# A change to a kernel

A Trainium2 kernel in raw Bass. Each change is traced through the code before it is run; then its result is given, and at the end why.

## The inputs

The reference program's inputs, by name, type and shape:

~~~text
L0_attn_x: float32 [1, 2048, 256]
L0_attn_q_w: float32 [256, 256]
L0_attn_q_b: float32 [256]
L0_attn_k_w: float32 [256, 256]
L0_attn_k_b: float32 [256]
L0_attn_v_w: float32 [256, 256]
L0_attn_v_b: float32 [256]
L0_attn_o_w: float32 [256, 256]
L0_attn_o_b: float32 [256]
L0_ffn_gate_w: float32 [704, 256]
L0_ffn_up_w: float32 [704, 256]
L0_ffn_down_w: float32 [256, 704]
L0_ffn_gate_s: float32 [704]
L0_ffn_up_s: float32 [704]
L0_ffn_down_s: float32 [256]
L0_c: float32 [1, 256]
L0_wmod: float32 [256, 1536]
L1_attn_wq: float32 [256, 256]
L1_attn_bq: float32 [256]
L1_attn_wk: float32 [256, 256]
L1_attn_bk: float32 [256]
L1_attn_wv: float32 [256, 256]
L1_attn_bv: float32 [256]
L1_attn_wo: float32 [256, 256]
L1_attn_bo: float32 [256]
L1_ffn_gate_w: float32 [8, 256]
L1_ffn_shared_wg: float32 [352, 256]
L1_ffn_shared_wu: float32 [352, 256]
L1_ffn_shared_wd: float32 [256, 352]
L1_ffn_exp_wg: float32 [8, 176, 256]
L1_ffn_exp_wu: float32 [8, 176, 256]
L1_ffn_exp_wd: float32 [8, 256, 176]
L1_c: float32 [1, 256]
L1_wmod: float32 [256, 1536]
~~~

## The kernel

This version passes the check below. Parts that the changes do not touch are left out, as marked.

~~~python
import math
from contextlib import ExitStack
import numpy as np
import concourse.bass as bass
from concourse import mybir
F32 = mybir.dt.float32
F16 = mybir.dt.float16
BF16 = mybir.dt.bfloat16
I32 = mybir.dt.int32
U32 = mybir.dt.uint32
ALU = mybir.AluOpType
ACT = mybir.ActivationFunctionType
AX = mybir.AxisListType
P = 128
T = 2048
D = 256
KD = D // P
NT = T // P
CH = 512
NCH = T // CH
TPC = CH // P
H = 16
HD = D // H
HG = 4
NG = H // HG
HP = HG // 2
NU = NCH * NG
# ... lines 28 to 33 left out
KM = M0
KS = M0 + 2
BIG = 2048.0
# ... lines 37 to 39 left out
NE = 8
# ... lines 41 to 43 left out
FS = (F0, F1)
FH = (F0, 2 * FE)
FB = (0, NE * FE)
NC = tuple(-(-f // P) for f in FH)
NLAY = 2
# ... lines 49 to 51 left out
TILES = tuple((2 * (hi - lo) * P + NE * (P - 1)) // P for lo, hi in ROUTE)
TILE0 = (0, TILES[0])
NTILE = sum(TILES)
HF = FE // 2
# ... lines 56 to 63 left out
def steps_of(y, n):
    return TPC * (n // NG + 1) if CAUSAL[y] else NT
def first_step(y, n):
    return sum(steps_of(y, m) for m in range(n))
S0 = [0, first_step(0, NU), first_step(0, NU) + first_step(1, NU)]
def chunks_of(y, n):
    return n // NG + 1 if CAUSAL[y] else NCH
def pairs_of(y, n):
    return [("max", y, n, hp, r, q) for hp in range(HP) for r in range(TPC) for q in range(chunks_of(y, n))]
def placed_at(y, n):
    return max(first_step(y, n) - LEAD, first_step(y, n - 1) + 1)
def block_work(y, block):
    n, r, q = block[2], block[4], block[5]
    return 100 + 2 * ((r + 1) * P if CAUSAL[y] and q == n // NG else CH)
def step_work(y, n, k):
    return HG * (60 + CH - (max(0, k - TPC * (n // NG)) * P if CAUSAL[y] else 0))
# ... lines 80 to 86 stand in the diff
        rates = [(due[n] - target) * work[s] / sum(work[s:placed_at(y, n)]) for n in range(NU) if placed_at(y, n) > s]
        target += max(0.0, *rates) if len(rates) > 1 else max(0.0, rates[0])
        while queue:
            n, share = queue[0][2], block_work(y, queue[0])
            loaded = n < NG or s >= first_step(y, n - NG + 1) + 2
            if not (loaded and done + share // 2 <= target) and s + 1 < placed_at(y, n):
                break
            given[s].append(queue.pop(0))
# ... lines 95 to 111 stand in the diff
        return [("rt", 0, k - 16 + RT_PIECES)]
    if n == NU - 1 and k == 0:
        return [("px", 0), ("dp", 0, 0)]
    if n == NU - 1 and k < DP_PIECES:
        return [("dp", 0, k)]
    if n == NU - 1:
# ... lines 118 to 123 stand in the diff
    todo = [[b for b in pairs_of(y, n) if b not in done] for n in range(NU)]
    total = first_step(y, NU)
    first = 6 if todo[0] else 0
    out = todo[0] + [("mp", y, 0)] + todo[1][:2] + [("mt", y, 0), ("place", y, 0)] + todo[1][2:6] if todo[0] else []
    given, ready = spread_blocks(y, todo[1][first:] + [b for part in todo[2:] for b in part])
    for n in range(NU):
        steps = steps_of(y, n)
        for k in range(steps):
            s = first_step(y, n) + k
            work = given[s]
            first, second = ((len(work) + 1) // 2, len(work)) if len(work) < 3 else ((len(work) + 2) // 3, (2 * len(work) + 2) // 3)
            m, j = (n, k - 1) if k else (n - 1, steps_of(y, n - 1) - 1 if n else 0)
            out.append(("sc", y, s, n, k, 0))
            out += work[:first]
            if s:
                out.append(("pv", y, s - 1, m, j, 0))
            if n and n % NG == 0 and k in (3, 4, 5):
                out.append({3: ("oq", y, n // NG - 1), 4: ("sa", 2 * y + 1, n // NG - 1), 5: ("na", 2 * y + 1, n // NG - 1)}[k])
            out.append(("sc", y, s, n, k, 1))
            out += work[first:second]
            if s:
                out.append(("pv", y, s - 1, m, j, 1))
            if s and k == 0:
# ... lines 147 to 154 stand in the diff
                i = n // NG - 1
                if k == 2:
                    out.append(("bt", y, i))
                if k == 3:
                    out.append(("op", y, i))
                if k == 4:
                    out.append(("st", 2 * y + 1, i))
                if k == 5:
                    out.append(("nm", 2 * y + 1, i))
                if k == 6:
# ... lines 165 to 172 stand in the diff
    return out
def tail(y, k):
    i = NCH - 1
    return [[("ft", y, NU - 1)], [("bt", y, i)], [("oq", y, i), ("op", y, i)],
            [("st", 2 * y + 1, i)], [("nm", 2 * y + 1, i)], [("ln", 2 * y + 1, i)]][k]
def early_blocks():
    first = [b for n in range(HG) for b in pairs_of(1, n) if b[5] == 0]
    return first + [b for n in range(HG) for q in range(1, NCH - 1) for b in pairs_of(1, n) if b[5] == q]
# ... lines 181 to 184 left out
def ffn0_walk():
# ... lines 186 to 189 left out
    def blocks(count):
        for _ in range(count):
            ready = [b for b in early if b[5] < loaded[0]]
            if not ready:
                return
            early.remove(ready[0])
            out.append(ready[0])
            done.append(ready[0])
    for c in range(NC[0]):
# ... lines 199 to 209 left out
    for tc in range(1, NCH):
        p = tc - 1
        for c in range(NC[0]):
# ... lines 213 to 231 left out
            if c == 5:
                project_keys(p, 1)
                if tc < NCH - 1:
# ... lines 235 to 237 left out
    p = NCH - 1
# ... lines 239 to 256 left out
def ffn1_walk():
    out = []
    left = [("sx", 0, m) for m in range(16 - DP_PIECES, 24)]
    for m, (tc, c) in enumerate([(tc, c) for tc in range(2) for c in range(NC[1])]):
# ... lines 261 to 267 stand in the diff
    queue = [[("cb", *it)] + late.pop(0) for it in back] + late
    tiles = []
    first = [(2 * z + 2, ("dn", 1, 1, z)) for z in range(2)]
    first += [(5, ("lg", 1))] + [(6 + k, ("rt", 1, k)) for k in range(RT_PIECES)] + [(6 + RT_PIECES, ("px", 1))]
    first += [(6 + RT_PIECES + k, ("dp", 1, k)) for k in range(DP_PIECES)]
    first += [(6 + RT_PIECES + DP_PIECES + k, ("sx", 1, k)) for k in range(8)]
    for s in range(NTILE + 3):
        for lag, kind in enumerate(("tx", "gu", "th", "dw")):
            if 0 <= s - lag < NTILE:
                tiles.append((kind, s - lag))
            if kind == "tx" and s + XB < NTILE:
# ... lines 279 to 281 left out
        tiles += [it for at, it in first if at == s]
        if s == NTILE + 1:
            tiles += hidden_pair(1, 2, 0)
    rest = []
    for tc in range(2, NCH):
        for c in range(NC[1]):
# ... lines 288 to 291 left out
            if c == NC[1] - 1 and tc > 2:
                rest += down_halves(1, tc - 1)
    rest += [it for part in queue for it in part] + down_halves(1, NCH - 1)
# ... lines 295 to 304 left out
    for it in (("qk", 0, 2, 0), ("ql", 0, 2, 0), ("ln", 0, 3), ("lh", 0, 3), ("xb", 0, 3), ("qk", 0, 2, 1), ("ql", 0, 2, 1), ("keys", 0, 2), ("v", 0, 2)):
# ... lines 306 to 311 left out
    for it in items:
        if it[0] in ("dm", "dn") and it[3] == 0 and open_one and (open_one[1:3] == it[1:3] or open_one[1:] == (1, NCH - 1, NC[1] - 1)):
            out.append(("hh", *open_one[1:]))
            open_one = None
        if it[0] in ("qk", "hg") and open_one and open_one[1] == 0 and open_one[3] == NC[0] - 1:
# ... lines 317 to 326 left out
    for it in items:
# ... lines 328 to 331 left out
def stages():
    middle, done = ffn0_walk()
    middle = with_high_features(with_halves(middle))
    first, tiles, rest = ffn1_walk()
    first, tiles = with_high_features(with_halves(first)), with_halves(tiles)
# ... lines 337 to 345 left out
    if item[0] in ("tx", "gu", "th", "dw"):
# ... lines 347 to 352 left out
        return (0, 1) if item[0] in ("max", "ft", "bt", "oq") or item[0:2] == ("ln", 1) else (2, 3)
# ... lines 354 to 356 left out
def adaln_two_layers(nc, a):
    ctx = ExitStack()
    with ctx:
        def sb(name, shape, dt=F32):
            return ctx.enter_context(nc.sbuf_tensor(name, shape, dt))
        def sem(name):
            return ctx.enter_context(nc.semaphore(name))
        KW = H // 2 * T // 2
        x_sb = sb("x_sb", [P, NT, D])
        key_region = sb("key_region", [P, 2 * KW])
        v_region = sb("v_region", [P, NT * H * VW])
        row_region = sb("row_region", [P, 2 * NG * HP * CH // 2])
        probs = sb("probs", [P, 2, HG, CH])
        hT = sb("hT", [P, NCH, KD * CH])
# ... lines 371 to 378 left out
        b_v = sb("b_v", [P, D])
        b_o = sb("b_o", [P, D])
        out_sb = sb("out_sb", [P, CH])
        rden = sb("rden", [P, TPC, HG])
# ... lines 383 to 388 stand in the diff
        eye2 = sb("eye2", [P, 2, P], BF16)
        neg_m = sb("neg_m", [P, 2, P], BF16)
        neg_e = sb("neg_e", [P, 2, P], BF16)
        gab = sb("gab", [P, NLAY, 2 * D])
        modc = sb("modc", [P, NLAY, 8])
        stats = sb("stats", [P, TPC, 6])
        mv = sb("mv", [P, 2, TPC, 2])
        rstd = sb("rstd", [P, 2, TPC])
# ... lines 397 to 401 left out
        gate_s = sb("gate_s", [P, NC[0]])
        up_s = sb("up_s", [P, NC[0]])
        down_s = sb("down_s", [P, D])
        gate_w = sb("gate_w", [P, KD, NE])
        gate_w16 = sb("gate_w16", [P, 2, KD, NE], F16)
        tri = sb("tri", [P, NE, NE])
        pre = sb("pre", [P, 2, P], F16)
        rung = sb("rung", [P, 2 * NT])
        brow = sb("brow", [P, 2, D])
        idx = sb("idx", [P, 2 * NT], U32)
        wsel = sb("wsel", [P, 2 * NT])
        expert = sb("expert", [P, NTILE], I32)
        keys = key_region[:, 0:KW].bitcast(F16).rearrange("p (h t) -> p h t", h=H // 2)
        v_sb = v_region[:, :].rearrange("p (t h c) -> p t h c", t=NT, h=H)
        rows = row_region[:, 0:NG * HP * CH // 2].bitcast(F16).rearrange("p (g h t) -> p g h t", g=NG, h=HP)
# ... lines 417 to 421 left out
        stage0 = KW + 2 * NC[0] * CH
# ... lines 423 to 425 left out
        hid = [[key_region[:, o + b * n * CH:o + (b + 1) * n * CH].bitcast(F16).rearrange("p (c k t) -> p c k t", c=n, k=2)
                for b in range(2)] for o, n in zip((KW, 0), NC)]
        hT32 = hT[:, :, :].rearrange("p q (k t) -> p q k t", k=KD)
        hT16 = [hT[:, q, :].bitcast(F16).rearrange("p (h k t) -> p h k t", h=2, k=KD) for q in range(NCH)]
        mod_t = [attn_region[:, b * TPC * D:(b + 1) * TPC * D].rearrange("p (k t) -> p k t", k=KD) for b in range(2)]
        down_t = key_region[:, 2 * KW - 2 * D:].rearrange("p (b d) -> p b d", b=2)
        raw_up_gate = []
        for y in range(NLAY):
            n = KD * FS[y]
            raw_up_gate.append([key_region[:, KW + i * n:KW + (i + 1) * n].rearrange("p (k f) -> p k f", k=KD) for i in range(2)])
        raw0 = KW + 2 * KD * F0
        raw_attn = [key_region[:, raw0 + i * KD * D:raw0 + (i + 1) * KD * D].rearrange("p (k n) -> p k n", k=KD) for i in range(3)]
        w16 = [w[:, :, :].rearrange("p k n -> p (k n)").bitcast(F16).rearrange("p (h k n) -> p h k n", h=2, k=KD) for w in (w_row, w_col, w_v)]
        w16_first = [row_region[:, NG * HP * CH // 2 + i * KD * D:NG * HP * CH // 2 + (i + 1) * KD * D].bitcast(F16).rearrange(
            "p (h k n) -> p h k n", h=2, k=KD) for i in range(3)]
        prob_words = probs[:, :, :, :].rearrange("p b h t -> p (b h t)")
        csb = prob_words[:, 0:2 * KD * P].rearrange("p (k n) -> p k n", k=2 * KD)
# ... lines 443 to 449 stand in the diff
        half_down = [[raw_down[y][:, c, :].bitcast(F16).rearrange("p (h d) -> p h d", h=2) for c in range(ND[y])] for y in range(NLAY)]
        down = [half_down[0], half_down[1][NX:]]
        down_rows = [[fsize(0, c) for c in range(NC[0])], [HF] * NX + [fsize(1, c) for c in range(NC[1])]]
        expert_down = key_region[:, KW:KW + NX * D].bitcast(F16).rearrange("p (e c h d) -> p e c h d", e=NE, c=2, h=2)
        expert_up_gate = ffn_w[:, :, :].rearrange("p i n -> p (i n)").bitcast(F16).rearrange(
            "p (i h k f) -> p i h k f", i=2, h=2, k=KD)
        up_gate = [[ffn_w[:, i, 0:KD * FS[y]].bitcast(F16).rearrange("p (h k f) -> p h k f", h=2, k=KD) for i in range(2)]
                   for y in range(NLAY)]
        tok = [row_region[:, 2048 + t * D:2048 + (t + 1) * D] if t < 8 else (w_row, w_col)[(t - 8) // 2][:, t % 2, :] if t < 12
               else row_region[:, (t - 12) * D:(t - 11) * D] for t in range(NT)]
        tok = [w.bitcast(F16) for w in tok]
        tok_t = [w_v[:, b, :] for b in range(2)]
        ro = [KW + ND[1] * D]
        def take(*shape, dt=F32):
# ... lines 464 to 468 left out
            sizes = {k: v for k, v in zip(names[1:], shape[1:])}
            return flat.rearrange(f"p ({' '.join(names)}) -> p {' '.join(names)}", **sizes) if len(shape) > 1 else flat
        RN = ROUTE[0][1]
        r_s, r_rank, r_w = take(RN, NE), take(RN, NE), take(RN, NE)
        r_sum, r_inv = take(RN), take(RN)
        mark = ro[0]
        r_gt, r_eq = take(RN, NE, NE), take(RN, NE, NE)
        ro[0] = mark
        d_sel = [take(RN, NE), take(RN, NE)]
        d_run = [take(8 + RN, NE, dt=F16), take(8 + RN, NE, dt=F16)]
# ... lines 479 to 497 left out
        s_x = [sem(f"x_loaded{tc}") for tc in range(NCH)]
# ... lines 499 to 504 left out
        s_wraw = sem("second_projection_weights_loaded")
        s_wh = sem("first_projection_weights_high")
        s_wl = sem("first_projection_weights_split")
        s_w16 = sem("second_projection_weights_split")
        s_wffn = [sem(f"ffn_weights_loaded{y}") for y in range(NLAY)]
        s_f16 = sem("ffn_weights_split")
        s_wdown = [sem(f"down_weights_loaded{y}") for y in range(NLAY)]
# ... lines 512 to 522 left out
        s_wd = sem("down_weights_scaled")
# ... lines 524 to 526 left out
        s_xh = sem("normed_ready")
        s_fill = [sem(f"slot_filled{b}") for b in range(len(SLOT_BANK))]
        s_free = [sem(f"slot_drained{b}") for b in range(len(SLOT_BANK))]
        s_h = sem("high_part_ready")
        s_part = [sem(f"parts_stored{b}") for b in range(2)]
# ... lines 532 to 537 stand in the diff
        s_p = sem("probs_ready")
        s_pv = sem("probs_used")
        s_oc = sem("attn_copied")
        s_g = sem("gate_product")
        s_sil = sem("silu_ready")
        s_ro = sem("routing_summed")
        s_dp = sem("slots_and_experts_known")
        s_tok = sem("token_rows_ready")
# ... lines 546 to 559 left out
        for n, items in enumerate(plan):
            used = set()
            for item in items:
                own = ({"hg": "hid", "oq": "op", "dm": "dn"}.get(item[0], item[0]), *item[1:])
                if item[0] in IN_SLOT and own not in slot:
                    family = slot_family(n, item)
                    turn[family] = turn.get(family, -1) + 1
# ... lines 567 to 576 left out
        for item in walk:
            seen[item[0]] = seen.get(item[0], 0) + 1
            nth[item] = seen[item[0]]
        def filled(*item):
            return s_fill[slot[item][0]], slot[item][1]
        def drained(*item):
            return s_free[slot[item][0]], slot[item][1]
# ... lines 584 to 607 left out
        def _(sp):
# ... lines 609 to 618 left out
            def load_second_projections():
                for dst, name in zip(raw_attn, ("w_row1", "w_col1", "w_v1")):
                    sp.dma_start(dst, a[name].rearrange("(k p) n -> p k n", p=P)).then_inc(s_wraw, 16)
            def load_ffn(y, i):
                name = ("w_gate", "w_up")[i]
                sp.dma_start(raw_up_gate[y][i], a[f"{name}{y}"].rearrange("(k p) n -> p k n", p=P)).then_inc(s_wffn[y], 16)
            def load_down(y):
                full, skip = FH[y] // P, ND[y] - NC[y]
                if y:
                    sp.dma_start(raw_down[1][0:HF, 0:NX, :], a["w_down1"][0:FB[1], :].rearrange("(c p) d -> p c d", p=HF)).then_inc(s_wdown[1], 16)
                sp.dma_start(raw_down[y][:, skip:skip + full, :],
                             a[f"w_down{y}"][FB[y]:FB[y] + full * P, :].rearrange("(c p) d -> p c d", p=P)).then_inc(s_wdown[y], 16)
                sp.dma_start(raw_down[y][0:FH[y] - full * P, skip + full, :],
                             a[f"w_down{y}"][FB[y] + full * P:FS[y], :]).then_inc(s_wdown[y], 16)
            def clear_slots(j):
                b = batch_of(j)
                at = (j - TILE0[b]) * P
                sp.dma_start(sorted_x[b][at:at + P, :], a["zero"]).then_inc(s_zero, 16)
            def load_tile(j):
                b = batch_of(j)
                at = (j - TILE0[b]) * P
                sp.wait_ge(s_sx[b], 16 * 2 * (ROUTE[b][1] - ROUTE[b][0]))
                sp.wait_ge(s_wd, 2)
                if j >= XB:
                    sp.wait_ge(*filled("tx", j - XB))
                sp.dma_start(xs[j % XB], sorted_x[b][at:at + P, :]).then_inc(s_xs[j % XB], 16)
            def store_tile(j):
                sp.wait_ge(*drained("dw", j))
                b = batch_of(j)
                at = (j - TILE0[b]) * P
                sp.dma_start(sorted_y[b][at:at + P, :], y_sb[j % YB]).then_inc(s_yx[j % YB], 16)
# ... lines 650 to 668 left out
            def load_rows(y, n):
                i, g = n // NG, n % NG
                sp.wait_ge(*parts_stored(y, i, 0))
                sp.wait_ge(s_e, HG * (S0[y] + first_step(y, n - NG + 1)))
# ... lines 673 to 681 left out
            def load_keys(y, q):
                sp.wait_ge(*parts_stored(y, q, 1))
                if y and q == 0:
                    sp.wait_ge(s_e, HG * S0[1])
                tok = slice(q * CH, (q + 1) * CH)
                for par in range(2):
                    for k, part in enumerate(COL_PARTS):
                        src = parts[1, part, :, tok].rearrange("(h r c) t -> r c h t", r=2, c=HD)[par]
                        lo = 64 * par + C0 + HD * k
                        sp.dma_start(keys[lo:lo + HD, :, tok], src).then_inc(s_key[q], 16)
            def place_maximum(y, n):
                sp.wait_ge(*drained("mt", y, n))
                for h in range(HG):
                    lo = 64 * (h % 2) + M0
                    sp.dma_start(rows[lo:lo + 2, n % NG, h // 2, :], mrow_t[32 * h:32 * h + 2, :]).then_inc(s_mrow, 16)
# ... lines 697 to 722 left out
            for it in walk:
# ... lines 724 to 733 left out
                elif it == ("load", 0, 0):
                    sp.wait_ge(*filled("mr"))
                    load_second_projections()
                elif it == ("load", 0, 1):
                    sp.wait_ge(*filled("v", 0, NCH - 1))
# ... lines 739 to 741 left out
                elif it == ("load", 1):
                    sp.wait_ge(*filled("op", 0, NCH - 1))
                    load_output(1)
                elif it == ("load", 2):
                    for side in range(2):
                        sp.wait_ge(*parts_stored(1, NCH - 1, side))
                    sp.wait_ge(*filled("dn", 0, NCH - 1, 1))
                    load_ffn(1, 0)
                    load_ffn(1, 1)
                elif it == ("load", 3):
                    sp.wait_ge(s_f16, 2)
# ... lines 753 to 759 left out
                elif it[0] == "ca" and it[2] and it[1] < 2 * TPC:
                    sp.wait_ge(s_cb, nth[it])
                    t = it[1]
                    sp.dma_start(a["out"][t * P:(t + 1) * P, :], x_sb[:, t, :]).then_inc(s_out, 16)
                elif it[0] == "dn" and it[1] == 1 and it[2] >= 2:
                    sp.wait_ge(*drained(*it))
                    for t in range(TPC * it[2] + 2 * it[3], TPC * it[2] + 2 * it[3] + 2):
                        sp.dma_start(a["out"][t * P:(t + 1) * P, :], x_sb[:, t, :]).then_inc(s_out, 16)
            sp.wait_ge(s_out, 16 * NT)
        @block.gpsimd
        def _(pool):
            chain = [0]
            def link(ins):
                chain[0] += 1
                ins.then_inc(s_pool, 1)
                pool.wait_ge(s_pool, chain[0])
            def reciprocal_root(q, tc):
# ... lines 777 to 780 left out
                link(nc.gpsimd.tensor_scalar(vare[:, :], mv[:, j % 2, :, 1], EPS, None, ALU.add))
                if j >= 2:
                    pool.wait_ge(s_xh, j - 1)
                nc.gpsimd.tensor_tensor(rstd[:, j % 2, :], vare[:, :], half[:, :], ALU.pow).then_inc(s_rstd, 1)
            def scale_wo(y):
                pool.wait_ge(s_mod, y + 1)
                pool.wait_ge(s_wattn, (128, 208)[y])
                for g in range(KD):
                    link(nc.gpsimd.tensor_tensor(w_o[:, g, :], w_o[:, g, :], gab[:, y, 0:D], ALU.mult))
                nc.gpsimd.tensor_tensor(b_o[:, :], b_o[:, :], gab[:, y, 0:D], ALU.mult).then_inc(s_wo, 1)
                pool.wait_ge(s_wo, y + 1)
            def add_bias(y, tc):
                pool.wait_ge(s_xh, nth["nm", 2 * y, tc])
                for t in range(TPC * tc, TPC * tc + TPC):
                    ins = nc.gpsimd.tensor_tensor(x_sb[:, t, :], x_sb[:, t, :], b_o[:, :], ALU.add)
                ins.then_inc(s_xb, 1)
            def low_weights():
                pool.wait_ge(s_wh, 1)
# ... lines 799 to 853 stand in the diff
                pool.wait_ge(s_zero, 16 * NTILE)
                pool.wait_ge(s_tok, hi // TPC)
                pool.wait_ge(s_dp, b + 1)
                nc.gpsimd.indirect_dma_start(sorted_x[b], bass.IndirectOffsetOnAxis(ap=idx[:, c * NT + t:c * NT + t + 1], axis=0),
                                             tok[t], None).then_inc(s_sx[b], 16)
# ... lines 859 to 868 left out
            def low_features(item):
                q, tc = item[1:]
                pool.wait_ge(s_high, nth[item])
                for c in range(KD):
                    ins = nc.gpsimd.tensor_tensor(hT16[tc][:, 1, c, :], mod_t[xh_buf(q, tc)][:, c, :], hT16[tc][:, 0, c, :], ALU.subtract)
                ins.then_inc(s_low, 1)
            def low_hidden(item):
# ... lines 876 to 878 left out
                nc.gpsimd.tensor_tensor(hid[y][tc % 2][0:f, c, 1, :], utmp[k % 2][0:f, :], hid[y][tc % 2][0:f, c, 0, :],
                                        ALU.subtract).then_inc(s_lo, 1)
            link(nc.gpsimd.memset(half[:, :], -0.5))
            pace = None
            for it in walk:
                if it[0] == "sc":
                    pace = s_p, HG * (S0[it[1]] + it[2])
# ... lines 886 to 891 left out
                elif it[0] == "ws":
                    low_weights()
                elif it[0] == "wo":
                    scale_wo(it[1])
# ... lines 896 to 912 stand in the diff
                elif it[0] == "cb":
                    pool.wait_ge(*pace)
                    gather_rows(it)
        @block.tensor
        def _(pe):
            def open_slot(item):
# ... lines 919 to 921 left out
                if b in (2, 3) and first_of.get(item) in (2, 4):
                    y = first_of[item] // 2 - 1
                    pe.wait_ge(s_p, HG * S0[y + 1])
                    pe.wait_ge(s_oc, NU * (y + 1))
                for m, tiles in TILE_SLOTS.items():
                    if b in tiles and item in first_of:
                        pe.wait_ge(s_free[m], last_before[5][m])
                    if b == m and first_of.get(item) == 6:
# ... lines 930 to 932 left out
            def modulation_gates(item):
                y = item[1]
                b = open_slot(item)
                for i, col in enumerate((2, 5)):
# ... lines 937 to 958 left out
            def ln(item):
                q, tc = item[1:]
                b = open_slot(item)
                pe.wait_ge(s_xh, nth["nm", q, tc])
# ... lines 963 to 966 left out
            def halves_of(y):
                if y:
                    pe.wait_ge(s_wattn, 208)
                    pe.wait_ge(s_w16, 1)
# ... lines 971 to 1017 left out
            def max_pair(item):
# ... lines 1019 to 1026 left out
                for par in range(2):
                    at = slice(64 * par, 64 * par + KM)
                    mm = pe.matmul(bank(b + par)[:, 0:w], rows[at, g, hp, r * P:(r + 1) * P],
                                   keys[at, g * HP + hp, q * CH:q * CH + w], start=True, stop=not last)
                if last:
                    for z in range(2):
                        for par in range(2):
                            at = slice(64 * par, 64 * par + 64)
                            mm = pe.matmul(bank(b + par)[:, w - P:w], eye2[at, z, :], neg_m[at, z, :], start=False, stop=(z == 1))
                mm.then_inc(filled(*item)[0], 1)
            def max_transpose(item):
                b = open_slot(item)
                pe.wait_ge(s_mp, nth["mp", item[1], item[2]])
# ... lines 1040 to 1043 left out
            def scores(y, s, n, jt, hp):
                i, g = n // NG, n % NG
                if jt == 0 and hp == 0:
                    pe.wait_ge(s_mrow, 64 * (y * NU + n + 1))
# ... lines 1048 to 1053 left out
                for par in range(2):
                    if e + par >= 3:
                        pe.wait_ge(s_p, e + par - 2)
                    at = slice(64 * par, 64 * par + KS)
# ... lines 1058 to 1061 left out
                if diag:
                    for z in range(2):
                        for par in range(2):
                            at = slice(64 * par, 64 * par + 64)
# ... lines 1066 to 1069 left out
            def values(y, s, n, jt, z):
# ... lines 1071 to 1073 left out
                if z == 0:
                    pe.wait_ge(s_p, HG * (S0[y] + s + 1))
                if jt == 0 and z == 0:
                    pe.wait_ge(*drained("v", y, (NCH - 1) if not CAUSAL[y] else i))
                    if y * NU + n:
                        pe.wait_ge(s_oc, y * NU + n)
# ... lines 1080 to 1092 left out
            def back_transpose(item):
                y, i = item[1:]
                b = open_slot(item)
                pe.wait_ge(*drained("ft", y, NG * i + NG - 1))
# ... lines 1097 to 1112 left out
            def gate(item):
# ... lines 1114 to 1116 left out
                pe.wait_ge(s_f16, y + 1)
# ... lines 1118 to 1131 left out
            def down_product(item, tiles):
# ... lines 1133 to 1135 left out
                if 0 in tiles:
                    open_slot(item)
                    pe.wait_ge(s_wd, y + 1)
                    pe.wait_ge(s_lo, max(low[:-1]))
                for r in tiles:
                    tok = slice((2 * z + r) * P, (2 * z + r + 1) * P)
# ... lines 1142 to 1150 left out
            def logits(item):
# ... lines 1152 to 1154 left out
                for t in range(lo, hi):
                    tok = slice(t % TPC * P, (t % TPC + 1) * P)
# ... lines 1157 to 1161 left out
            def prefixes(item):
# ... lines 1163 to 1169 left out
                pe.matmul(bank(b)[:, 0:n * NE], pre[:, 1, :], own[:, 8 * NE:(8 + n) * NE], start=False, stop=True).then_inc(filled(*item)[0], 1)
# ... lines 1171 to 1196 left out
            def tile_down(item):
                j = item[1]
                b = open_slot(item)
                pe.wait_ge(s_wd, 2)
# ... lines 1201 to 1259 left out
        def _(act):
# ... lines 1261 to 1313 left out
            def copy_out(item):
                y, n = item[1:]
                act.wait_ge(s_pv, S0[y] + first_step(y, n + 1))
                if nth[item] > 1:
                    u = nth[item] - 2
                    act.wait_ge(*filled("ft", u // NU, u % NU))
                nc.scalar.activation(out_sb[:, :], bank(SUM_BANK), ACT.Identity).then_inc(s_oc, 1)
            def copy_features(item):
# ... lines 1322 to 1325 left out
                elif y:
                    act.wait_ge(*split_of(2, NCH - 1))
                else:
                    act.wait_ge(*split_of(0, NCH - 1))
# ... lines 1330 to 1365 left out
            def router_exp(item):
                lo, hi = ROUTE[item[1]]
                act.wait_ge(*filled(*item))
                act.wait_ge(s_f16, 2)
# ... lines 1370 to 1403 left out
        def _(dve):
            chain = [0]
            def link(ins):
                chain[0] += 1
                ins.then_inc(s_dve, 1)
                dve.wait_ge(s_dve, chain[0])
# ... lines 1410 to 1429 left out
            def shift_rows(item):
                dve.wait_ge(*filled(*item))
                V.tensor_scalar(brow[:, 0, :], bank(bank_of(item))[:, 0:D], 1.0, None, ALU.add)
                V.tensor_copy(brow[:, 1, :], bank(bank_of(item))[:, D:2 * D]).then_inc(drained(*item)[0], 1)
            def raw_gates(item):
                dve.wait_ge(*filled(*item))
                V.tensor_copy(gab[:, item[1], :], bank(bank_of(item))).then_inc(drained(*item)[0], 1)
            def gates(y):
# ... lines 1438 to 1442 left out
                V.scalar_tensor_tensor(g, gtmp[:, 0, :], -1.0, gtmp[:, 1, :], ALU.add, ALU.mult).then_inc(s_mod, 1)
# ... lines 1444 to 1453 left out
            def stats_of(q, tc):
# ... lines 1455 to 1458 left out
                if j >= 2:
                    dve.wait_ge(s_xh, j - 1)
                    dve.wait_ge(s_rstd, j - 1)
                if q == 3 and tc >= 2:
                    dve.wait_ge(s_tok, tc - 1)
# ... lines 1464 to 1467 left out
            def normed_two(q, tc, z):
# ... lines 1469 to 1476 left out
                elif q == 2 and tc:
                    dve.wait_ge(*split_of(1, NCH - 1))
                elif q == 2:
                    dve.wait_ge(*filled("bt", 0, NCH - 1))
# ... lines 1481 to 1484 left out
            def normed(q, tc):
                if ("na", q, tc) not in nth:
                    normed_two(q, tc, 0)
                normed_two(q, tc, 1).then_inc(s_xh, 1)
# ... lines 1489 to 1497 left out
            def value(item):
                y, tc = item[1:]
                dve.wait_ge(*filled(*item))
                V.tensor_tensor(v_sb[:, TPC * tc:TPC * tc + TPC, :, 0:HD],
                                both(bank_of(item)).rearrange("p (t h c) -> p t h c", t=TPC, h=H),
                                b_v[:, :].rearrange("p (h c) -> p h c", h=H).unsqueeze(1).to_broadcast([P, TPC, H, HD]),
                                ALU.add).then_inc(drained(*item)[0], 1)
            def normalise(item):
                y, n = item[1:]
                g, b = n % NG, bank_of(item)
                if g == 0 and n:
                    dve.wait_ge(*filled("bt", y, n // NG - 1))
                elif g == 0 and y:
                    dve.wait_ge(*split_of(2, NCH - 2))
                elif g == 0:
                    dve.wait_ge(*split_of(0, NCH - 2))
# ... lines 1514 to 1516 left out
                V.tensor_tensor(attn_n[:, :, g * GF:(g + 1) * GF].rearrange("p t (h c) -> p t h c", h=HG),
                                sums[:, :, :, 0:HD], rden[:, :, :].unsqueeze(3).to_broadcast([P, TPC, HG, HD]),
                                ALU.mult).then_inc(drained(*item)[0], 1)
                dve.wait_ge(*drained(*item))
            def add_attention(item):
# ... lines 1522 to 1524 left out
                tiles = x_sb[:, TPC * i:TPC * i + TPC, :].rearrange("p t d -> p (t d)")
                V.tensor_tensor(tiles, both(bank_of(item)), tiles, ALU.add).then_inc(drained(*item)[0], 1)
            def add_ffn(item):
                y, tc, z = item[1:]
                dve.wait_ge(*filled(*item))
                if y:
                    dve.wait_ge(s_tok, tc + 1)
                if y and tc >= 2:
                    dve.wait_ge(s_cb, max(nth[it] for it in walk if it[0] == "ca" and it[1] // TPC == tc))
                tiles = x_sb[:, TPC * tc + 2 * z:TPC * tc + 2 * z + 2, :].rearrange("p t d -> p (t d)")
                V.tensor_tensor(tiles, bank(bank_of(item)), tiles, ALU.add).then_inc(drained(*item)[0], 1)
            def reduce_pair(item):
                y, n, hp, r, q = item[1:]
                last = CAUSAL[y] and q == n // NG
# ... lines 1539 to 1541 left out
                at = r * HG + 2 * hp
                V.tensor_reduce(mpart[:, n % NG, at:at + 2, q:q + 1], psum[:, b:b + 2, 0:w], AX.X, ALU.max).then_inc(
                    drained(*item)[0], 1)
            def max_parts(item):
                y, n = item[1:]
# ... lines 1547 to 1558 stand in the diff
                dve.wait_ge(s_sil, k)
                dve.wait_ge(*filled(*item))
                if k > 2:
                    dve.wait_ge(s_lo, k - 2)
                t, up = utmp[k % 2][0:f, :], psum[0:f, b + 1, :]
                if y == 0:
                    ins = V.scalar_tensor_tensor(t, up, up_s[0:f, c:c + 1], sil[k % 2][0:f, :], ALU.mult, ALU.mult)
                else:
                    ins = V.tensor_tensor(t, up, sil[k % 2][0:f, :], ALU.mult)
                ins.then_inc(drained(*item)[0], 1)
            def low_hidden(item):
# ... lines 1570 to 1572 left out
                V.tensor_tensor(hid[y][tc % 2][0:f, c, 1, :], utmp[k % 2][0:f, :], hid[y][tc % 2][0:f, c, 0, :],
                                ALU.subtract).then_inc(s_lo, 1)
            def router(part, piece):
# ... lines 1576 to 1578 left out
                mine = score.unsqueeze(3).to_broadcast([P, n, NE, NE])
                other = score.unsqueeze(2).to_broadcast([P, n, NE, NE])
                if piece == 0:
                    dve.wait_ge(*drained("lg", part))
                    link(V.tensor_scalar(score, score, 1.0, None, ALU.add))
# ... lines 1584 to 1614 left out
            def dispatch(part, piece):
# ... lines 1616 to 1618 left out
                if piece == 0:
                    dve.wait_ge(*filled("px", part))
                    link(V.tensor_copy(d_pos[:, 0:n, :], sums[:, 0:n * NE].rearrange("p (t e) -> p t e", e=NE)))
                    V.tensor_scalar(d_tiles, sums[:, n * NE:(n + 1) * NE], 1.0 / P, None, ALU.mult).then_inc(drained("px", part)[0], 1)
# ... lines 1623 to 1656 left out
            def tile_hidden(item):
# ... lines 1658 to 1661 left out
                V.tensor_tensor(hid_x[j % 2], bank(bank_of(item))[:, FE:2 * FE], gate_x[j % 2], ALU.mult).then_inc(drained(*item)[0], 1)
            def tile_hidden_low(item):
                j = item[1]
                dve.wait_ge(s_hx, j + 1)
                V.tensor_tensor(half_x[j % 2][0:HF, :, 1, :], bank(bank_of(item))[0:HF, 0:2 * P].rearrange("p (c t) -> p c t", c=2),
                                half_x[j % 2][0:HF, :, 0, :], ALU.subtract).then_inc(drained(*item)[0], 1)
            def add_routed(item):
# ... lines 1669 to 1675 left out
                V.scalar_tensor_tensor(x_sb[:, t, :], back[k % GB], wsel[:, c * NT + t:c * NT + t + 1], x_sb[:, t, :],
                                       ALU.mult, ALU.add).then_inc(s_cb, 1)
# ... lines 1678 to 1785 left out
~~~

## The check

Each version is built for the chip and then run in the instruction-level simulator with its race detector on. The run must end, and the outputs must be finite and agree with the reference within bounds. A version can fail by a data race, a semaphore race, a deadlock, NaN or inf, wrong values, a read of memory that it has not written, or a refusal by the build. The simulator fills memory that was never written with NaN and refuses most reads of bytes that still belong to an earlier tile. The race detector takes semaphore waits and drains, with what follows from them, as order. Queue order serves between TensorE's matmuls and transposes, except in the row-tile case below; on another engine it does not order a compute instruction's write after an earlier compute instruction's read, whatever the distance. It also counts as data races, when nothing orders them, two engines on one PSUM bank and 32-partition quadrant, reads included; two matmuls from different row tiles of one tiling mode into one bank and quadrant; and two Pool instructions in which different Q7 cores both read or both write the same 16 partitions, the cores being counted from each operand's start partition. A wait on an engine's compute instruction covers its earlier compute instructions. Most reads of SBUF or PSUM bytes last written under another tensor's name are refused, padding included.

## Change 1, to the kernel above

~~~diff
--- before.py
+++ after.py
@@ -80,7 +80,7 @@
 def spread_blocks(y, queue):
     work = [step_work(y, n, k) * (CHUNK_END.get(k, 1) if y and n and n % NG == 0 else 1) for n in range(NU) for k in range(steps_of(y, n))]
     queue = list(queue)
-    given, ready = [[] for _ in work], {}
+    given, ready, found = [[] for _ in work], {}, {}
     due = {n: sum(block_work(y, b) for b in queue if b[2] <= n) for n in range(NU)}
     done, target = 0, 0.0
     for s in range(placed_at(y, NU - 1)):
@@ -95,17 +95,28 @@
             done += share
             if not queue or queue[0][2] != n:
                 given[s].append(("mp", y, n))
-                ready[s + 1] = ready.get(s + 1, []) + [n]
+                found[n] = s
+    for n, s in found.items():
+        at = min(s + 2, first_step(y, n) - 2, found.get(n + 1, s + 3) - 1)
+        ready[at] = ready.get(at, []) + [n]
     return given, ready
 def during_attention(y, n, k):
     if not y:
         if k == 1 and NG <= n < 2 * NG:
-            return [("load", 0, n - NG)] + {0: [("wp",)], 1: [("wd", 0)], 3: [("wf", 0)]}.get(n - NG, [])
+            return [("load", 0, n - NG)] + [("wp", 0)] * (n == NG)
+        if n == NG and k in (2, 3):
+            return [("wp", k - 1)]
+        if n == NG + 2 and 2 <= k < 2 + NC[0]:
+            return [("wd", 0, k - 2)]
         s = first_step(0, n) + k - first_step(0, NG)
-        return [("zero", s // 2)] if s >= 0 and s % 2 == 0 and s // 2 < NTILE else []
-    first = {(0, 1): [("load", 2)], (1, 0): [("wf", 1)], (3, 0): [("load", 3)], (5, 0): [("wd", 1)]}.get((n, k), [])
-    if first:
-        return first
+        more = [("wf", 0, k - 1)] if n == 2 * NG + 1 and 1 <= k < 1 + 2 * KD else []
+        return more + ([("zero", s // 2)] if s >= 0 and s % 2 == 0 and s // 2 < NTILE else [])
+    if (n, k) in ((0, 1), (3, 0)):
+        return [("load", 2 + int(n > 0))]
+    if n == 1 and k % 2 == 0 and k < 4 * KD:
+        return [("wf", 1, k // 2)]
+    if n in (5, 6) and NS * (n - 5) + k < NX + NC[1] and k < NS:
+        return [("wd", 1, NS * (n - 5) + k)]
     if n == NU - NG and k == 10:
         return [("lg", 0)]
     if n == NU - 2 and k >= 16 - RT_PIECES:
@@ -118,6 +129,9 @@
         return [("sx", 0, k - DP_PIECES)]
     return []
 CHUNK_END = {2: 0.5, 3: 0.0, 4: 0.5, 5: 0.5, 6: 0.25}
+TOKEN_STEPS = (7, 11, 12, 13)
+NX = 2 * NE
+NS = 12
 RT_PIECES = 6
 DP_PIECES = 4
 def attention_walk(y, done):
@@ -147,8 +161,6 @@
                 out.append(("oc", y, n - 1))
             if k == 0 and n and n + 3 < NU:
                 out.append(("rows", y, n + 3))
-            for m in ready.get(s, []):
-                out += [("mt", y, m), ("place", y, m)]
             if k == 1 and n:
                 out.append(("ft", y, n - 1))
             if n and n % NG == 0:
@@ -165,8 +177,10 @@
                     out.append(("ln", 2 * y + 1, i))
                 if k == 7:
                     out.append(("lh", 2 * y + 1, i))
-                if k == 7 and y:
-                    out.append(("tk", i))
+                if k in TOKEN_STEPS and y:
+                    out.append(("tk", i, TOKEN_STEPS.index(k)))
+            for m in ready.get(s, []):
+                out += [("mt", y, m), ("place", y, m)]
             out += work[second:]
             out += during_attention(y, n, k)
     out += [("pv", y, total - 1, NU - 1, steps_of(y, NU - 1) - 1, z) for z in range(2)] + [("oc", y, NU - 1)]
@@ -261,7 +275,7 @@
         out += [("hg", 1, tc, c)] + left[3 * m:3 * m + 1] + [("hid", 1, tc, c)] + left[3 * m + 1:3 * m + 2] + tail(1, m) + left[3 * m + 2:3 * m + 3]
         if m == 4:
             out += down_halves(1, 0)
-    out.append(("tk", NCH - 1))
+    out += [("tk", NCH - 1, r) for r in range(TPC)]
     out += [("xs", j) for j in range(XB)]
     back = [(t, c) for t in range(NT) for c in range(2)]
     late = [[]] * AFTER + [[("ca", *it)] for it in back]
@@ -383,6 +397,7 @@
         mrow_t = sb("mrow_t", [P, CH], F16)
         mpart = sb("mpart", [P, NG, TPC * HG, NCH])
         mx = sb("mx", [P, TPC * HG])
+        m_high = sb("m_high", [P, TPC * HG])
         mp = sb("mp", [P, TPC * HG, 32], F16)
         ident = sb("ident", [P, P])
         identh = sb("identh", [P, P], F16)
@@ -443,7 +458,6 @@
         gtmp = prob_words[:, 2 * KD * P:2 * KD * P + 4 * D].rearrange("p (k n) -> p k n", k=2)
         sil = [probs[:, 0, b, :] for b in range(2)]
         utmp = [probs[:, 0, 2 + b, :] for b in range(2)]
-        NX = 2 * NE
         ND = (NC[0], NX + NC[1])
         raw_down = [row_region[:, NG * HP * CH // 2:NG * HP * CH // 2 + NC[0] * D].rearrange("p (c d) -> p c d", c=NC[0]),
                     key_region[:, KW:KW + ND[1] * D].rearrange("p (c d) -> p c d", c=ND[1])]
@@ -532,6 +546,7 @@
         s_key = [sem(f"keys_loaded{q}") for q in range(NCH)]
         s_rows = sem("first_chunk_rows_loaded")
         s_row = [sem(f"rows_loaded{g}") for g in range(NG)]
+        s_mx = sem("maxima_ready")
         s_mp = sem("max_parts_ready")
         s_mrow = sem("max_rows_placed")
         s_e = sem("scores_ready")
@@ -799,55 +814,73 @@
                 for w, wh in zip((w_row, w_col, w_v), w16_first):
                     ins = nc.gpsimd.tensor_tensor(wh[:, 1, :, :], w[:, :, :], wh[:, 0, :, :], ALU.subtract)
                 ins.then_inc(s_wl, 1)
-            def split_projections():
-                pool.wait_ge(s_wraw, 48)
-                pool.wait_ge(*filled("v", 0, NCH - 1))
-                for raw, w in zip(raw_attn, w16):
-                    link(nc.gpsimd.tensor_copy(w[:, 0, :, :], raw))
-                    ins = nc.gpsimd.tensor_tensor(w[:, 1, :, :], raw, w[:, 0, :, :], ALU.subtract)
-                ins.then_inc(s_w16, 1)
-            def split_ffn(y):
-                pool.wait_ge(s_wffn[y], 32)
-                if y:
+            def split_projection(p):
+                if p == 0:
+                    pool.wait_ge(s_wraw, 48)
+                    pool.wait_ge(*filled("v", 0, NCH - 1))
+                raw, w = raw_attn[p], w16[p]
+                link(nc.gpsimd.tensor_copy(w[:, 0, :, :], raw))
+                ins = nc.gpsimd.tensor_tensor(w[:, 1, :, :], raw, w[:, 0, :, :], ALU.subtract)
+                if p == len(w16) - 1:
+                    ins.then_inc(s_w16, 1)
+                else:
+                    link(ins)
+            def split_ffn(y, p):
+                if p == 0 and y:
+                    pool.wait_ge(s_wffn[y], 32)
                     pool.wait_ge(*filled("hid", 0, NCH - 1, NC[0] - 1))
-                else:
+                elif p == 0:
+                    pool.wait_ge(s_wffn[y], 32)
                     pool.wait_ge(s_const, 16 * 11)
                     link(nc.gpsimd.tensor_copy(gate_w16[:, 0, :, :], gate_w[:, :, :]))
                     link(nc.gpsimd.tensor_tensor(gate_w16[:, 1, :, :], gate_w[:, :, :], gate_w16[:, 0, :, :], ALU.subtract))
-                for d in range(KD):
-                    for i in range(2):
-                        link(nc.gpsimd.tensor_copy(up_gate[y][i][:, 0, d, :], raw_up_gate[y][i][:, d, :]))
-                        ins = nc.gpsimd.tensor_tensor(up_gate[y][i][:, 1, d, :], raw_up_gate[y][i][:, d, :],
-                                                      up_gate[y][i][:, 0, d, :], ALU.subtract)
-                ins.then_inc(s_f16, 1)
-            def split_down(y):
-                pool.wait_ge(s_wdown[y], 32 + 16 * y)
-                if y == 0:
+                d, i = p // 2, p % 2
+                link(nc.gpsimd.tensor_copy(up_gate[y][i][:, 0, d, :], raw_up_gate[y][i][:, d, :]))
+                ins = nc.gpsimd.tensor_tensor(up_gate[y][i][:, 1, d, :], raw_up_gate[y][i][:, d, :],
+                                              up_gate[y][i][:, 0, d, :], ALU.subtract)
+                if p == 2 * KD - 1:
+                    ins.then_inc(s_f16, 1)
+                else:
+                    link(ins)
+            def split_down(y, c):
+                if c == 0:
+                    pool.wait_ge(s_wdown[y], 32 + 16 * y)
+                if y == 0 and c == 0:
                     for side in range(2):
                         pool.wait_ge(*parts_stored(0, NCH - 1, side))
                     link(nc.gpsimd.tensor_tensor(gab[:, y, D:2 * D], gab[:, y, D:2 * D], down_s[:, :], ALU.mult))
-                for c, f in enumerate(down_rows[y]):
-                    w = half_down[y][c]
-                    link(nc.gpsimd.tensor_tensor(down_t[0:f, c % 2, :], raw_down[y][0:f, c, :], gab[0:f, y, D:2 * D], ALU.mult))
-                    link(nc.gpsimd.tensor_copy(w[0:f, 0, :], down_t[0:f, c % 2, :]))
-                    ins = nc.gpsimd.tensor_tensor(w[0:f, 1, :], down_t[0:f, c % 2, :], w[0:f, 0, :], ALU.subtract)
-                    if c < ND[y] - 1:
-                        link(ins)
-                ins.then_inc(s_wd, 1)
-            def token_rows(tc):
+                f, w = down_rows[y][c], half_down[y][c]
+                link(nc.gpsimd.tensor_tensor(down_t[0:f, c % 2, :], raw_down[y][0:f, c, :], gab[0:f, y, D:2 * D], ALU.mult))
+                link(nc.gpsimd.tensor_copy(w[0:f, 0, :], down_t[0:f, c % 2, :]))
+                ins = nc.gpsimd.tensor_tensor(w[0:f, 1, :], down_t[0:f, c % 2, :], w[0:f, 0, :], ALU.subtract)
+                if c == ND[y] - 1:
+                    ins.then_inc(s_wd, 1)
+                else:
+                    link(ins)
+            def token_rows(tc, r):
                 j = nth["nm", 3, tc] - 1
-                pool.wait_ge(s_xh, j + 1)
-                pool.wait_ge(*drained("mr"))
-                for t in range(TPC * tc, TPC * tc + TPC):
-                    v, r = tok_t[t % 2], t % TPC
-                    link(nc.gpsimd.tensor_scalar(v, x_sb[:, t, :], mv[:, j % 2, r, 0:1], rstd[:, j % 2, r:r + 1], ALU.subtract, ALU.mult))
-                    link(nc.gpsimd.tensor_tensor(v, v, brow[:, 0, :], ALU.mult))
-                    link(nc.gpsimd.tensor_tensor(v, v, brow[:, 1, :], ALU.add))
-                    link(nc.gpsimd.tensor_copy(tok[t][:, 0:D], v))
-                    ins = nc.gpsimd.tensor_tensor(tok[t][:, D:2 * D], v, tok[t][:, 0:D], ALU.subtract)
-                    if t % TPC < TPC - 1:
-                        link(ins)
-                ins.then_inc(s_tok, 1)
+                if r == 0:
+                    pool.wait_ge(s_xh, j + 1)
+                    pool.wait_ge(*drained("mr"))
+                t = TPC * tc + r
+                v = tok_t[t % 2]
+                link(nc.gpsimd.tensor_scalar(v, x_sb[:, t, :], mv[:, j % 2, r, 0:1], rstd[:, j % 2, r:r + 1], ALU.subtract, ALU.mult))
+                link(nc.gpsimd.tensor_tensor(v, v, brow[:, 0, :], ALU.mult))
+                link(nc.gpsimd.tensor_tensor(v, v, brow[:, 1, :], ALU.add))
+                link(nc.gpsimd.tensor_copy(tok[t][:, 0:D], v))
+                ins = nc.gpsimd.tensor_tensor(tok[t][:, D:2 * D], v, tok[t][:, 0:D], ALU.subtract)
+                if r == TPC - 1:
+                    ins.then_inc(s_tok, 1)
+                else:
+                    link(ins)
+            def max_halves(item):
+                u = item[1] * NU + item[2]
+                pool.wait_ge(s_mx, u + 1)
+                if u:
+                    pool.wait_ge(*filled("mt", (u - 1) // NU, (u - 1) % NU))
+                link(nc.gpsimd.tensor_scalar(mp[:, :, 0], mx[:, :], -1.0 / BIG, None, ALU.mult))
+                link(nc.gpsimd.tensor_scalar(m_high[:, :], mp[:, :, 0], -BIG, None, ALU.mult))
+                nc.gpsimd.tensor_tensor(mp[:, :, 1], m_high[:, :], mx[:, :], ALU.subtract).then_inc(s_mp, 1)
             def scatter_rows(b, m):
                 lo, hi = ROUTE[b]
                 t, c = lo + m // 2, m % 2
@@ -896,17 +929,19 @@
                 elif it[0] == "xb":
                     add_bias(*it[1:])
                 elif it[0] == "wp":
-                    split_projections()
+                    split_projection(it[1])
                 elif it[0] == "wf":
-                    split_ffn(it[1])
+                    split_ffn(*it[1:])
                 elif it[0] == "wd":
-                    split_down(it[1])
+                    split_down(*it[1:])
+                elif it[0] == "mp":
+                    max_halves(it)
                 elif it[0] == "lh":
                     low_features(it)
                 elif it[0] == "hh" and it[1] == 0:
                     low_hidden(it)
                 elif it[0] == "tk":
-                    token_rows(it[1])
+                    token_rows(*it[1:])
                 elif it[0] == "sx":
                     pool.wait_ge(*pace)
                     scatter_rows(*it[1:])
@@ -1547,12 +1582,10 @@
                 mine = [it for it in walk if it[0:3] == ("max", y, n)]
                 for it in mine[-2:]:
                     dve.wait_ge(*drained(*it))
-                link(V.tensor_reduce(mx[:, :], mpart[:, n % NG, :, 0:chunks_of(y, n)], AX.X, ALU.max))
                 u = y * NU + n
                 if u:
-                    dve.wait_ge(*filled("mt", (u - 1) // NU, (u - 1) % NU))
-                link(V.tensor_scalar(mp[:, :, 0], mx[:, :], -1.0 / BIG, None, ALU.mult))
-                V.scalar_tensor_tensor(mp[:, :, 1], mp[:, :, 0], -BIG, mx[:, :], ALU.mult, ALU.subtract).then_inc(s_mp, 1)
+                    dve.wait_ge(s_mp, u)
+                V.tensor_reduce(mx[:, :], mpart[:, n % NG, :, 0:chunks_of(y, n)], AX.X, ALU.max).then_inc(s_mx, 1)
             def hidden(item):
                 y, tc, c = item[1:]
                 k, f, b = nth[item], fsize(y, c), bank_of(item)
~~~

### Trace

1. Hunks in order.
 - `spread_blocks`: `mt`/`place` of n move from step s+1 to `min(s + 2, first_step(y, n) - 2, found.get(n + 1, s + 3) - 1)`.
 - `during_attention`: `wp`, `wd`, `wf` are cut into pieces, with new early returns.
 - Constants `TOKEN_STEPS`, `NX`, `NS` are added.
 - `attention_walk`: the `ready` loop moves lower, and `tk` is split by row.
 - `ffn1_walk`: `tk` is split for the last chunk.
 - New buffer `m_high` (64 B per partition), new semaphore `s_mx`.
 - Pool helpers are cut into pieces, and `max_halves` is new on Pool. It touches `mx`, `m_high`, `mp` and `s_mp`.
 - Pool dispatch changes. DVE `max_parts` keeps only the reduce, incrementing `s_mx`.

2. Placement of `mt`. Could it come before its `mp`? `mp` n lies in `given[s]`. `mt` at step s+1 or later is safe; at step s it could precede the last third of `work`. That needs `found[n+1]` at most s+1, so a whole unit's blocks (8 or more) within one step, or a small LEAD. In layer 0, `placed_at` is at least `first_step(n-1)+1`, so with 4 steps per unit the forced point is s = first-4 and `at` can be first-2. LEAD is left out, so the layer 1 bound is not closed numerically, but the target spreads blocks by rate. Nothing printed shows a collision. The third term puts `mt` n before `mp` n+1, which matches the Pool wait on `filled("mt", ...)`.

3. `mx` and `mp`. DVE writes `mx` for u after `dve.wait_ge(s_mp, u)`. Pool reads it after `pool.wait_ge(s_mx, u + 1)`. For u=0 there is no DVE wait, and Pool waits for 1. For u=1 DVE waits for `s_mp` 1, which Pool raises on its last of three instructions, the first two being linked. At u=31 DVE waits for 31. The read of `mx` therefore ends before the next write. The write of `mp` waits for `mt` u-1, so the PE read is over.

4. `mpart`. The old `link` after the reduce is gone. Can `reduce_pair` for n+4 write `mpart[:, n % NG]` with no order after the reduce's read? Between them, `max_parts` of n+1 waits for `s_mp` u, and Pool raised that only after `s_mx`. For layer 1's early blocks after unit 15 of layer 0, `normalise` of the last unit waits for `ft`. That follows the values, the scores, `s_mrow`, `mt`, `s_mp` and `s_mx`. Both are ordered.

5. Arithmetic. Old second half: `mp0 * -BIG - mx`. New: `m_high = mp0 * -BIG`, then `m_high - mx`. BIG is 2048, a power of two, so values are equal. All operands are SBUF, legal for Pool.

6. Layer 1 pieces. `early_blocks` takes q up to 2 for layer 1's first units, so layer 1 has 16 steps per unit. `wf` 1: n=1, k=0,2,4,6 gives p=0..3, and p=3 raises `s_f16` to 2. `("load", 3)` at (3, 0) needs 2 and comes later. `wd` 1: n=5, k=0..11 gives c=0..11, and n=6 gives c=12 onward up to NX+NC[1]-1. At most 24 fit; NC[1] is left out.

7. Token rows. Steps 7, 11, 12, 13 exist in a 16-step unit. r=0 takes `s_xh`; r=3 raises `s_tok`. `stats_of(3, 2)` at n=12, k=4 waits for `s_tok` 1, raised at n=4, k=13. The temporary `v` alternates, and links separate its uses. The `x_sb` reads end before `add_ffn`, which waits for `s_tok` tc+1.

8. Layer 0 pieces and the shared function's other result. Old code returned early for y=0 only when `k == 1 and NG <= n < 2 * NG`; all other steps fell to the `("zero", s // 2)` line. With `s = first_step(0, n) + k - first_step(0, NG)`, k=1 gives an odd s whenever the units before it have a multiple of 4 steps, so the old early return lost no even s. Do the new early returns lose any?
 - `if n == NG and k in (2, 3): return [("wp", k - 1)]`. At n=4, k=2, s=2, so `("zero", 1)` was emitted before. Now only `("wp", 1)` is returned. At k=3, s=3 is odd and nothing is lost.
 - `if n == NG + 2 and 2 <= k < 2 + NC[0]: return [("wd", 0, k - 2)]`. Layer 0 is taken as the causal one, with 8 steps in units 4 and 5, so s=16+k. k=2, 4, 6 give s=18, 20, 22: `("zero", 9)`, `("zero", 10)`, `("zero", 11)` are lost. `c == 5` in `range(NC[0])` suggests at least 6 pieces, so all three fall in the range.
 - n=9 with `wf` keeps its zeros: `more + (...)`.

9. Are those indices below NTILE? `TILES` sums `(2 * (hi - lo) * P + NE * (P - 1)) // P`. For 16 tiles of tokens over the batches this is at least 32 + 7 = 39. So zeros 1, 9, 10 and 11 were all needed. Even if layer 0 had 16 steps per unit, n=4, k=2 still gives s=2 and loses zero 1.

10. Who counts them? `clear_slots(j)` does `sp.dma_start(...).then_inc(s_zero, 16)`, one per zero item. `scatter_rows` on Pool does `pool.wait_ge(s_zero, 16 * NTILE)`. With four items missing, `s_zero` ends at 16*(NTILE-4), and even one missing leaves it short by 16. No other printed line increments `s_zero` or emits `("zero", ...)`; the SP dispatch of that item is left out, and the diff does not alter it. Pool stops at the first `sx`, in layer 1's unit 15.

11. What follows. `s_sx[0]` is not raised, `load_tile` never passes its wait, and Pool's later `tk`, `mp` and `cb` items never run. SP's final `sp.wait_ge(s_out, 16 * NT)` is not met. Nothing reads the unzeroed slots first, because the wait lies in front of the scatter and the tile loads.

12. Weighing. The handoff of the maxima to Pool is ordered by `s_mx` and `s_mp`. The `mt` placement is open for unseen LEAD and could also end in a hang. The lost zero items are certain on every schedule: `s_zero` cannot reach 16*NTILE. The forecast is a deadlock at Pool's first scatter.

Verdict before the run: it deadlocks (chance of passing: 3 in 100).

### Result

The version deadlocked.

~~~text
DeadlockException: Deadlock detected!
simulate(): machine quiescent with 7 timeline(s) still parked — deadlock:
  Core 0: PL is stuck at I-1744 (EventSemaphore, just before kernel.py:890): slots_cleared (Sem180) is 672 and must be >= 736. Everything found on this core that adds to it has run; SP I-379 (DMACopy, kernel.py:651) is the last in program order.
  Core 0: ACT is stuck at I-25863 (Activation, kernel.py:1307): slot_filled1 (Sem137) is 461 and must be >= 462. PE I-17302 (Matmult, kernel.py:1000) would add 1, but comes 8 instructions after I-17294, where PE is stuck; 7 more instructions would add to it.
  Core 0: DVE is stuck at I-29017 (EventSemaphore, just before kernel.py:1517): ln_rstd_ready (Sem134) is 15 and must be >= 16. PL I-1907 (TensorTensor, kernel.py:799) would add 1, but comes 94 instructions after I-1744, where PL is stuck.
  Core 0: PE is stuck at I-17294 (EventSemaphore, just before kernel.py:1000): slot_drained1 (Sem147) is 460 and must be >= 461. DVE I-29026 (TensorTensor, kernel.py:1570) would add 1, but comes 7 instructions after I-29017, where DVE is stuck; 8 more instructions would add to it.
  Core 0: SP is stuck at I-649 (EventSemaphore, just before kernel.py:659): rows_scattered0 (Sem181) is 0 and must be >= 384. PL I-1747 (DMACopy, kernel.py:890) would add 16, but comes 2 instructions after I-1744, where PL is stuck; 23 more instructions would add to it.
~~~

## Trying a fix

Steps 8 to 10 of the trace found this fault. `slots_cleared` is `s_zero`, raised 16 per `zero` item: 736 is 16 * 46 and 672 is 16 * 42. The four missing items are `("zero", 1)`, `("zero", 9)`, `("zero", 10)` and `("zero", 11)`, dropped by the new `wp` and `wd` returns.

~~~diff
--- before.py
+++ after.py
@@ -105,10 +105,10 @@
         if k == 1 and NG <= n < 2 * NG:
             return [("load", 0, n - NG)] + [("wp", 0)] * (n == NG)
-        if n == NG and k in (2, 3):
-            return [("wp", k - 1)]
-        if n == NG + 2 and 2 <= k < 2 + NC[0]:
-            return [("wd", 0, k - 2)]
         s = first_step(0, n) + k - first_step(0, NG)
         more = [("wf", 0, k - 1)] if n == 2 * NG + 1 and 1 <= k < 1 + 2 * KD else []
+        if n == NG and k in (2, 3):
+            more = [("wp", k - 1)]
+        if n == NG + 2 and 2 <= k < 2 + NC[0]:
+            more = [("wd", 0, k - 2)]
         return more + ([("zero", s // 2)] if s >= 0 and s % 2 == 0 and s // 2 < NTILE else [])
     if (n, k) in ((0, 1), (3, 0)):
~~~

The `wp` and `wd` pieces keep their steps, and each even s now also emits its `zero` item, so `s_zero` reaches 736 and the first scatter can go on. The restored items are plain DMAs from SP, as in the passing kernel, and add no wait. The main risk is a second fault behind the scatter, in the last `tk` rows or the expert tiles, which the failed run never reached. Their printed waits look sound. Chance of passing: 86 in 100.

The patched version passed the check.

The run confirms that the clears again reach the count the scatter needs, and that no second fault follows it; it was not run on a chip. The patch cures the fault and gives up nothing: each piece keeps its step and shares it with the clear due there. The cause's indices 9, 10 and 11 rest on layer 0 being causal, which a left-out line sets; the message proves only that four are missing.

## Why change 1 failed

The deciding rule, from the code and the message, is that a wait for a fixed total never passes when its increments add up to less; no order of the engines makes up for an increment that was never issued. Before the change, layer 0's early return fell only at k = 1, where s is odd and no clear is due. A chip would hang too: the Trainium skill's page on debugging hangs lists unsatisfiable semaphore waits as a usual cause (not run).

The trace in hindsight. The forecast of a deadlock at Pool's first scatter was right. Steps 8 and 10 decided it. Two side remarks are false. Step 2 says that `found[n+1]` at most s+1 needs a whole unit's blocks "within one step", but they may begin in step s, behind `mp` n, and end in step s+1; this did not matter here. Step 11 says "Pool's later `tk`, `mp` and `cb` items never run", but no `mp` item is left by then: the first `sx` is in unit 15, and the last `mp` is placed before that unit starts. Four missing increments agree with step 8's assumption that layer 0 is causal and with at least five `wd` pieces, but do not prove that layer 0 is causal: with 16 steps per unit the same values of k would lose four items as well. Step 2 rested on the left-out LEAD; the patched version keeps that placement and passed, which settles the doubt for this check.

To carry over. When work is cut into pieces and scheduled at more steps through early returns, list what each of those steps used to emit. Then recount the increments of every semaphore whose wait expects a fixed total.
